# A change to a kernel

A Trainium2 kernel in Tile. Each change is traced through the code before it is run; then its result is given, and at the end why.

## The inputs

The reference program's inputs, by name, type and shape:

~~~text
x: float32 [64, 32, 256]
ctx_512: float32 [64, 257, 64]
L0_xattn_Wq: float32 [256, 256]
L0_xattn_Wkv_expand: float32 [512, 64]
L0_xattn_Wout: float32 [256, 256]
L0_attn_g_norm: float32 [256]
L0_attn_Wq: float32 [256, 2048]
L0_attn_Wkv: float32 [256, 256]
L0_attn_Wout: float32 [2048, 256]
L0_attn_g_out: float32 [256]
L0_ffn_Wr: float32 [16, 256]
L0_ffn_br: float32 [16]
L0_ffn_W1: float32 [1024, 256]
L0_ffn_W2: float32 [256, 1024]
L1_xattn_Wq: float32 [2048, 256]
L1_xattn_w_kc_q: float32 [16, 128, 192]
L1_xattn_w_kc_kv: float32 [16, 128, 64]
L1_xattn_W_qr: float32 [16, 192, 64]
L1_xattn_W_kr: float32 [16, 64, 64]
L1_xattn_Wo: float32 [256, 2048]
L1_attn_Wq: float32 [16, 256, 16]
L1_attn_bq: float32 [16, 16]
L1_attn_Wk: float32 [4, 256, 16]
L1_attn_bk: float32 [4, 16]
L1_attn_Wv: float32 [4, 256, 16]
L1_attn_bv: float32 [4, 16]
L1_ffn_router_w: float32 [256, 8]
L1_ffn_gate_w: float32 [8, 256, 512]
L1_ffn_up_w: float32 [8, 256, 512]
L1_ffn_down_w: float32 [8, 512, 256]
~~~

## The kernel

This version passes the check below. Parts that the changes do not touch are left out, as marked.

~~~python
from contextlib import ExitStack
import concourse.bass as bass
import concourse.tile as tile
from concourse import mybir
from concourse._compat import with_exitstack
F32 = mybir.dt.float32
AF = mybir.ActivationFunctionType
ALU = mybir.AluOpType
AX = mybir.AxisListType
PSUM = bass.MemoryType.PSUM
P = 128
B, S, D = 64, 32, 256
NT = B * S // P
NG = NT // 4
KC = D // P
NKV, DC = 257, 64
# ... lines 17 to 20 left out
DP = D + 4
# ... lines 22 to 29 left out
def bc(ap, axis, n):
    shape = list(ap.shape)
    shape.insert(axis, n)
    return ap.unsqueeze(axis).to_broadcast(shape)
@with_exitstack
def perceiver_kernel(ctx: ExitStack, tc: tile.TileContext, a: dict, out: bass.AP):
    nc = tc.nc
    const = ctx.enter_context(tc.tile_pool(name="const", bufs=1))
# ... lines 38 to 67 left out
    for o in range(KC):
        nc.sync.dma_start(
            a_kv[0:DC, o * P : (o + 1) * P].rearrange("p (r z) -> p r z", r=4),
# ... lines 71 to 74 left out
    def load_ctxa(g):
        src_ = a["ctxa"].rearrange("d (t c) -> d t c", c=P)[:, 4 * g : 4 * g + 4, :]
        nc.sync.dma_start(ctxa[0:DC, 4 * g : 4 * g + 4, :], src_)
        nc.sync.dma_start(ctxa[DC:P, 4 * g : 4 * g + 4, 0:64], src_[:, :, 64:P])
# ... lines 79 to 92 left out
    ident = cst[:, C_ID : C_ID + P]
    blk = cst[:, C_BLK : C_BLK + P]
    m8 = cst[:, C_M8 : C_M8 + 8]
    m4 = cst[:, C_M4 : C_M4 + 4]
    caus = cst[:, C_CAUS : C_CAUS + S]
    desc = cst[:, C_DESC : C_DESC + 16]
    pad = const.tile([P, DP], F32, name="pad")
    def write_pad(n_):
        nc.vector.memset(pad, 0.0)
        nc.vector.memset(pad[:, D : D + 1], 2.0 * B * S)
        r0 = n_ * NE * P
        nc.sync.dma_start(
            srt[r0 : r0 + NE * P].rearrange("(j p) c -> p j c", p=P), bc(pad, 1, NE)
# ... lines 106 to 115 left out
    def rstd_of(mv, n, name, power=False):
        if power:
            rs = sm(f"lnr_{name}", [P, n])
            nc.gpsimd.tensor_scalar(rs, mv[:, :, 1], EPS, None, ALU.add)
            nc.gpsimd.tensor_tensor(rs, rs, mhalf[:, 0:n], ALU.pow)
            return rs
        ve = sm(f"lnv_{name}", [P, n])
        nc.vector.tensor_scalar_add(ve, mv[:, :, 1], EPS)
        sd = sm(f"lns_{name}", [P, n])
        nc.scalar.activation(sd, ve, AF.Sqrt)
        rs = sm(f"lnr_{name}", [P, n])
        nc.vector.reciprocal(rs, sd)
        return rs
# ... lines 129 to 134 left out
    def ln_scale(mv, name, twice=False, power=False):
        rs = rstd_of(mv, 4, name, power)
        if twice:
            v2 = sm(f"lnw_{name}", [P, 4, 2])
            nc.vector.tensor_tensor(v2[:, :, 1], mv[:, :, 1], rs, ALU.mult)
            nc.vector.tensor_tensor(v2[:, :, 1], v2[:, :, 1], rs, ALU.mult)
            rs2 = rstd_of(v2, 4, f"{name}b", power)
            nc.vector.tensor_tensor(rs2, rs2, rs, ALU.mult)
            rs = rs2
        sh = sm(f"lnh_{name}", [P, 4])
        nc.vector.scalar_tensor_tensor(sh, mv[:, :, 0], -1.0, rs, ALU.mult, ALU.mult)
        return rs, sh
    def ln_out(x_, rs, sh, i, name, act=False):
        y = xnp.tile([P, D], F32, tag="xn", name=f"xn_{name}_{i}")
        if act:
            nc.scalar.activation(
                y, x_, AF.Identity, scale=rs[:, i : i + 1], bias=sh[:, i : i + 1]
            )
        else:
            nc.vector.scalar_tensor_tensor(
                y,
                x_,
                rs[:, i : i + 1],
                sh[:, i : i + 1].to_broadcast([P, D]),
                ALU.mult,
                ALU.add,
            )
        return y
    def ln_group(g, name, twice=False, act=False, power=False, sign=None):
# ... lines 164 to 166 left out
        rs, sh = ln_scale(mv, f"{name}{g}", twice, power)
        return [ln_out(xs[4 * g + i], rs, sh, i, f"{name}{g}", act) for i in range(4)]
    def norm(g, part, name, mvs, lat):
        if g >= NG:
            return
        two = range(2 * (part % 2), 2 * (part % 2) + 2)
# ... lines 173 to 177 left out
        else:
            if part == 2:
                mv, rs = mvs[g]
                sh = sm(f"lnh_{name}{g}", [P, 4])
                nc.vector.scalar_tensor_tensor(sh, mv[:, :, 0], -1.0, rs, ALU.mult, ALU.mult)
                mvs[g] = rs, sh
# ... lines 184 to 186 left out
    def transposed(xn, ps, g, name, gain=None):
        xT = xtp.tile([P, KC, 512], F32, tag="xT", name=f"xT_{name}{g}")
        for k in range(KC):
            tp = ps.tile([P, 512], F32, tag="mm", name=f"tp_{name}{g}_{k}")
            for i in range(4):
                nc.tensor.transpose(
                    tp[:, i * P : (i + 1) * P], xn[i][:, k * P : (k + 1) * P], ident
                )
            if gain is None:
                nc.scalar.copy(xT[:, k, :], tp)
# ... lines 197 to 199 left out
    def transposed_part(xn, xT, ps, k, name, tag="mm"):
        tp = ps.tile([P, 512], F32, tag=tag, name=f"tp_{name}_{k}")
        for i in range(4):
            nc.tensor.transpose(tp[:, i * P : (i + 1) * P], xn[i][:, k * P : (k + 1) * P], ident)
        nc.scalar.copy(xT[:, k, :], tp)
    def softmax_rows(s_ps, t, work, name):
        s = work.tile([P, NH, S], F32, tag="s", name=f"s_{name}{t}")
        nc.vector.scalar_tensor_tensor(
# ... lines 208 to 210 left out
            bc(caus4, 1, 4),
            ALU.mult,
            ALU.add,
        )
        mx = sm(f"mx_{name}{t}", [P, NH])
        nc.vector.tensor_reduce(mx, s, AX.X, ALU.max)
        nc.gpsimd.tensor_tensor(s, s, bc(mx, 2, S), ALU.subtract)
        return s
    def heads_on_partitions(s, ps, t, work, name):
        pt = ps.tile([P, 512], F32, tag="PT", name=f"ptp_{name}{t}")
        sf = s.rearrange("p h k -> p (h k)")
        for c in range(4):
            nc.tensor.transpose(pt[:, c * P : (c + 1) * P], sf[:, c * P : (c + 1) * P], ident)
        pT = work.tile([P, 4, P], F32, tag="pT", name=f"pT_{name}{t}")
        nc.scalar.copy(pT.rearrange("p c q -> p (c q)"), pt)
        return pT
    mask2 = const.tile([P, 2], F32, name="mask2")
    nc.vector.tensor_reduce(
        mask2, m8.rearrange("p (r w) -> p w r", r=4), AX.X, ALU.add
    )
    caus4 = const.tile([P, P], F32, name="caus4")
    nc.vector.tensor_copy(caus4.rearrange("p (h k) -> p h k", h=4), bc(caus, 1, 4))
# ... lines 233 to 239 left out
    def scores(s_ps, qT, kd, i):
        for o in range(KC):
            for j in range(4):
                for r in range(4):
                    rs = slice(32 * r, 32 * r + 32)
                    nc.tensor.matmul(
                        s_ps[j * S : (j + 1) * S, r, o * 64 : (o + 1) * 64],
                        qT[rs, o, i * P + j * S : i * P + (j + 1) * S],
                        kd[rs, o % kd.shape[1], 4 * i + j].rearrange("p w k -> p (w k)"),
                        start=True,
                        stop=True,
                        tile_position=(32 * r, 32 * j),
# ... lines 252 to 264 left out
    def keys_of(g, ps, part):
# ... lines 266 to 269 left out
        for i in range(2 * part, 2 * part + 2):
# ... lines 271 to 279 left out
            nc.scalar.copy(kv[:, i, :], kv_ps)
# ... lines 281 to 290 left out
    def turn_keys(g, ps):
        kv = keys[g]
        kT_ps = ps.tile([P, 512], F32, tag="mm", name=f"kTp{g}")
        for i in range(4):
            nc.tensor.transpose(kT_ps[:, i * P : (i + 1) * P], kv[:, i, :P], ident)
# ... lines 296 to 298 left out
    with tc.tile_pool(name="wA", bufs=2) as work, tc.tile_pool(
        name="psA", bufs=1, space=PSUM
    ) as ps1, tc.tile_pool(
        name="psA2", bufs=2, space=PSUM
    ) as ps2, tc.manual_schedule(engines={mybir.EngineType.PE}):
# ... lines 304 to 311 left out
        feats, sc, vals, turned, ctxo = {}, {}, {}, {}, {}
        def group(g, part):
            if g >= NG:
                return
            if g not in feats:
                qT = work.tile([P, KC, 512], F32, tag="qT", name=f"qTa{g}")
                kd = work.tile([P, KC, 16, 2, S], F32, tag="kd", name=f"kda{g}")
                feats[g] = [qT, kd, None]
            if part == 0:
                feats[g][2] = transposed(lat.pop(g), ps2, g, "a")
            qT, kd, xT = feats[g]
            for o in range(KC):
                osl = slice(o * P, (o + 1) * P)
                if part == 1:
# ... lines 326 to 330 left out
                    nc.scalar.copy(qT[:, o, :], q_ps)
                if part == 2:
                    k_ps = ps2.tile([P, 512], F32, tag="mm", name=f"ka{g}_{o}")
                    nc.tensor.matmul(
                        k_ps,
                        a_kv[0:DC, osl],
                        ctxa[0:DC, 4 * g : 4 * g + 4, :],
# ... lines 338 to 347 left out
        def score(t):
            g, i = divmod(t, 4)
            qT, kd, _ = feats[g]
            s_ps = ps1.tile([P, 4, 512], F32, tag="S", name=f"S_a{t}")
# ... lines 352 to 355 left out
        def share(t):
            s = sc[t]
            su = sm(f"su_a{t}", [P, NH])
            nc.vector.tensor_reduce(su, s, AX.X, ALU.add)
            ri = sm(f"ri_a{t}", [P, NH])
            nc.vector.reciprocal(ri, su)
            nc.gpsimd.tensor_tensor(s, s, bc(ri, 2, S), ALU.mult)
            if t < 2:
                load_x(2 + t, su)
        def values(t):
            vd = vals[t] = work.tile([P, 4, 4, 4, NH], F32, tag="vd", name=f"vda{t}", bufs=3)
            v_ps = [ps2.tile([P, 512], F32, tag="mm", name=f"va{t}_{z}") for z in range(2)]
            for jj in range(2):
                for z in range(2):
                    zs = slice(64 * z, 64 * z + 64)
                    for r in range(4):
                        nc.tensor.matmul(
                            v_ps[z][32 * r : 32 * r + 32, jj * D : (jj + 1) * D],
                            ctxa[zs, t, jj * S : (jj + 1) * S],
                            a_kv[zs, D : 2 * D],
                            start=True,
                            stop=True,
                            tile_position=(64 * z, 32 * r),
                        )
            for z in range(2):
                for jj in range(2):
                    nc.vector.tensor_tensor(
                        vd[:, 2 * z + jj],
                        v_ps[z][:, jj * D : (jj + 1) * D].rearrange(
                            "p (c h d) -> p c h d", c=4, h=4
                        ),
                        bc(bc(m4, 2, 16), 1, 4),
                        ALU.mult,
                    )
        def gather(t):
            pT, vd = turned.pop(t), vals.pop(t)
            o_ps = ps1.tile([P, KC, P], F32, tag="o", name=f"oa{t}")
# ... lines 393 to 403 left out
            nc.scalar.copy(oT, o_ps)
# ... lines 405 to 417 left out
        def project(t):
            oT = ctxo.pop(t)
            y_ps = ps1.tile([P, D], F32, tag="o", name=f"ya{t}")
# ... lines 421 to 434 left out
        values(0)
# ... lines 436 to 445 left out
        for t in range(NT + 2):
# ... lines 447 to 450 left out
            if t + 1 < NT:
                values(t + 1)
            if t < NT:
                turned[t] = heads_on_partitions(sc.pop(t), ps1, t, work, "a")
# ... lines 455 to 469 left out
    def choose_turn(g, ps, work):
        xn = choice[g]
        xT = choice[g] = work.tile([P, KC, 512], F32, tag="xTr", name=f"xTr{g}", bufs=1)
        for k in range(KC):
            tp = ps.tile([P, 512], F32, tag="mm", name=f"tpr{g}_{k}")
            for i in range(4):
                nc.tensor.transpose(
                    tp[:, i * P : (i + 1) * P], xn[i][:, k * P : (k + 1) * P], ident
                )
            nc.scalar.copy(xT[:, k, :], tp)
        return xT
    def choose_blocks(g, ps, work):
# ... lines 482 to 493 left out
        nc.vector.tensor_tensor(lg, l_ps, bc(vec[:, V_BR : V_BR + 16], 1, 4), ALU.add)
        mx = sm(f"mxc_{g}", [P, 4])
        nc.vector.tensor_reduce(mx, lg, AX.X, ALU.max)
        nc.vector.tensor_tensor(lg, lg, bc(mx, 2, 16), ALU.subtract)
        nc.scalar.activation(lg, lg, AF.Exp)
        su = sm(f"suc_{g}", [P, 4])
        nc.vector.tensor_reduce(su, lg, AX.X, ALU.add)
        ri = sm(f"ric_{g}", [P, 4])
        nc.vector.reciprocal(ri, su)
        nc.vector.tensor_tensor(lg, lg, bc(ri, 2, 16), ALU.mult)
        mask = work.tile([P, 4, 16], F32, tag="mask", name=f"maskc{g}", bufs=1)
        choice[g] = lg, mx, mask
    def choose_best(g, work, rounds):
        lg, mx, mask = choice[g]
        for r in rounds:
            nc.vector.tensor_reduce(mx, lg, AX.X, ALU.max)
            eq = work.tile([P, 4, 16], F32, tag="eq", name=f"eqc{g}_{r}", bufs=1)
            nc.vector.tensor_tensor(eq, lg, bc(mx, 2, 16), ALU.is_equal)
            nc.vector.tensor_tensor(eq, eq, bc(desc, 1, 4), ALU.mult)
            m2 = sm(f"m2c_{g}_{r}", [P, 4])
            nc.vector.tensor_reduce(m2, eq, AX.X, ALU.max)
            one = mask
            if r:
                one = work.tile([P, 4, 16], F32, tag="one", name=f"onec{g}_{r}", bufs=1)
            nc.vector.tensor_tensor(one, eq, bc(m2, 2, 16), ALU.is_equal)
            if r < 3:
                nc.vector.scalar_tensor_tensor(lg, one, -2.0, lg, ALU.mult, ALU.add)
            if r:
                nc.vector.tensor_add(mask, mask, one)
    def choose_store(g, ps, work):
        mask = choice.pop(g)[2]
        mT_ps = ps.tile([16, 512], F32, tag="mm", name=f"mTp{g}")
        for i in range(4):
            nc.tensor.transpose(mT_ps[:, i * P : (i + 1) * P], mask[:, i, :], ident)
# ... lines 528 to 569 left out
        for name, (pattern, mult, n) in COUNTS.items():
# ... lines 571 to 580 left out
        one = const.tile([P, P], F32, name="one")
# ... lines 582 to 587 left out
    ctd = dram.tile([DC, B, NKV], F32, name="ctd")
    nad = dram.tile([P, B, 2, DC], F32, name="nad")
    lkd = dram.tile([B, DC], F32, name="lkd")
# ... lines 591 to 594 left out
    for name, col in (("cosN", C_COSN), ("sinN", C_SINN)):
        tab = const.tile([P, 2, DC], F32, name=name)
        for c, p0, r, k0, n_k in RUNS:
            nc.sync.dma_start(
                tab[p0 : p0 + n_k, c, :],
                a["consts"][k0 : k0 + n_k, col + r * DC : col + (r + 1) * DC],
# ... lines 601 to 604 left out
    def fetch(t, work):
# ... lines 606 to 612 left out
        na = work.tile([P, 4, 2, DC], F32, tag="rna", name=f"rna{t}", bufs=1)
# ... lines 614 to 617 left out
    def rotate(t, work):
        ct, rt, na = fetched.pop(t)
        nt = work.tile([P, 4, 2, DC], F32, tag="rnt", name=f"rnt{t}", bufs=1)
        mul = nc.gpsimd.tensor_tensor
        mul(ct, ct, bc(cosT, 1, 2), ALU.mult)
        mul(rt, rt, bc(sinT, 1, 2), ALU.mult)
        mul(ct, ct, rt, ALU.add)
# ... lines 625 to 628 left out
        mul(nt[:, :, :, 0:32], na[:, :, :, 32:64], bc(sinN[:, :, 0:32], 1, 4), ALU.mult)
        mul(nt[:, :, :, 32:64], na[:, :, :, 0:32], bc(sinN[:, :, 32:64], 1, 4), ALU.mult)
        mul(na, na, bc(cosN, 1, 4), ALU.mult)
        mul(na, na, nt, ALU.add)
        nc.sync.dma_start(nad[:, 4 * t : 4 * t + 4], na)
    with tc.tile_pool(name="wB", bufs=2) as work, tc.tile_pool(
        name="psB", bufs=1, space=PSUM
    ) as ps1, tc.tile_pool(name="psB2", bufs=2, space=PSUM) as ps2, tc.manual_schedule(
# ... lines 637 to 642 left out
    ):
        def rotate_last():
            lk, lsw, lco, lsi = (
                work.tile([B, DC], F32, name=f"last{z}", bufs=1) for z in range(4)
# ... lines 647 to 651 left out
            for tab, col in ((lco, C_COSN), (lsi, C_SINN)):
                nc.sync.dma_start(
                    tab,
                    a["consts"][LAST : LAST + 1, col + 2 * DC : col + 3 * DC].to_broadcast([B, DC]),
# ... lines 656 to 658 left out
            nc.gpsimd.tensor_tensor(lk, lk, lsw, ALU.add)
# ... lines 660 to 665 left out
        def query_part(n_):
# ... lines 667 to 685 left out
            hsl = slice(2 * h2, 2 * h2 + 2)
            nc.scalar.copy(qT[:, hsl, :], q_ps)
# ... lines 688 to 696 left out
        def similar(t):
# ... lines 698 to 700 left out
            s_ps = ps1.tile([P, 512], F32, tag="S", name=f"Sb{t}")
            ss_ps = ps1.tile([P, 512], F32, tag="W", name=f"ssb{t}", bufs=4)
# ... lines 703 to 729 left out
        def share(t):
            pT = sims[t]
            den = ps1.tile([P, 512], F32, tag="W", name=f"denb{t}", bufs=4)
# ... lines 733 to 736 left out
        def gather(t):
# ... lines 738 to 740 left out
            av = [ps1.tile([P, 512], F32, tag="W", name=f"avb{t}_{j}", bufs=4) for j in range(4)]
            for j in range(4):
                jsl = slice(j * S, (j + 1) * S)
                nc.tensor.matmul(av[j], kv[jsl, i, P:], pT[jsl, :], start=True, stop=True)
            for j in range(4):
                jsl = slice(j * S, (j + 1) * S)
# ... lines 747 to 749 left out
                else:
                    nc.scalar.copy(oT[:, :, jsl], avr)
        def project(t):
            oT = ctxo.pop(t)
            y_ps = outs[t] = ps1.tile([P, D], F32, tag="y", name=f"yb{t}")
# ... lines 755 to 760 left out
        def norm_stats(t):
            mv = sm(f"lnm_bo{t}", [P, 1, 2])
            stats(mv[:, 0, :], outs[t], f"bo{t}")
            ve = sm(f"lnv_bo{t}", [P, 1])
            nc.vector.tensor_scalar_add(ve, mv[:, :, 1], EPS)
            sd = sm(f"lns_bo{t}", [P, 1])
            nc.scalar.activation(sd, ve, AF.Sqrt)
            outs[t] = outs[t], mv, sd
        def norm_out(t):
            y_ps, mv, sd = outs.pop(t)
            rs = sm(f"lnr_bo{t}", [P, 1])
            nc.vector.reciprocal(rs, sd)
# ... lines 773 to 776 left out
            nc.vector.tensor_scalar(yn, y_ps, mv[:, 0, 0:1], rs, ALU.subtract, ALU.mult)
            nc.gpsimd.tensor_tensor(yn, yn, vec[:, V_GOUT : V_GOUT + D], ALU.mult)
            nc.gpsimd.tensor_tensor(xs[t], xs[t], yn, ALU.add)
        def load_c(z):
            for dst, key, n_ in ((c_1, "c_w1T", KC), (c_2, "c_w2T", 8)):
                src = a[key].rearrange("(k p) o -> p k o", p=P)
                h = slice(z * n_ // 2, (z + 1) * n_ // 2)
# ... lines 784 to 895 left out
    with tc.tile_pool(name="wC", bufs=2) as work, tc.tile_pool(
# ... lines 897 to 899 left out
    ):
# ... lines 901 to 906 left out
        d_kr = weight(wdp, "d_kr", [DC, NH, DC])
        nc.sync.dma_start(d_kr, a["d_kr"])
        d_rt = []
        for z in range(2):
            d_rt.append(weight(wdp, f"d_rt{z}", [DC, 8, 192]))
            nc.sync.dma_start(d_rt[z], a["d_rt"][:, 8 * z : 8 * z + 8, :])
        d_c = weight(wdp, "d_c", [P, NH, DC])
        nc.sync.dma_start(d_c, a["d_c"])
        m = w1.tile([P, KC, NH * DC], F32, name="d_m")
        n = w1.tile([P, NH // 2, D], F32, name="d_n")
        t1 = w1.tile([P, 2, NH, DC], F32, tag="t1", name="d_t1")[0:96]
        t2 = work.tile([P, NH, DC], F32, name="d_t2", bufs=1)
        zs, lkb, lkT = d_q[:, 0:8, :], d_q[:, 8, 0:P], d_q[:, 8, P:D]
        def chain_1(z, c):
            p_ps = ps2.tile([96, 8, DC], F32, tag="w", name=f"t1p{z}_{c}")
# ... lines 922 to 930 left out
        def chain_2(z):
            p_ps = ps2.tile([P, 8, DC], F32, tag="w", name=f"t2p{z}")
# ... lines 933 to 942 left out
        def chain_m(z, k):
            p_ps = ps2.tile([P, 8, DC], F32, tag="w", name=f"mp{z}_{k}")
# ... lines 945 to 952 left out
            nc.scalar.copy(m[:, k, z * 512 : (z + 1) * 512], p_ps.rearrange("p h d -> p (h d)"))
        def chain_n(r2):
# ... lines 955 to 965 left out
            nc.scalar.copy(n[:, 2 * r2 : 2 * r2 + 2, :], p_ps)
        def last_load():
            nc.vector.memset(lkb, 0.0)
            for hh in range(2):
                nc.sync.dma_start(lkb[hh * B : hh * B + B, hh * DC : hh * DC + DC], lkd)
        def last_turn():
            p_ps = ps2.tile([P, P], F32, tag="w", name="lkp")
            nc.tensor.transpose(p_ps, lkb, ident)
            nc.scalar.copy(lkT, p_ps)
        def last_out(r2):
# ... lines 976 to 980 left out
            nc.scalar.copy(zs[:, 2 * r2 : 2 * r2 + 2, :], p_ps)
# ... lines 982 to 996 left out
        def d_queries(gh, r2, ps, tag):
# ... lines 998 to 1010 left out
            nc.scalar.copy(
# ... lines 1012 to 1021 left out
        rot0 = d_context(
            0, w1.tile([P, 4, NKV], F32, name="ct_d0"), w1.tile([P, 4, 2, DC], F32, name="na_d0")
# ... lines 1024 to 1064 left out
    with mbw, wd1:
        wd.close()
        wc.close()
        wep = ctx.enter_context(tc.tile_pool(name="wep", bufs=1, side="right"))
        with tc.tile_pool(name="wD", bufs=2) as work, tc.tile_pool(
            name="psD", bufs=1, space=PSUM
        ) as ps1, tc.tile_pool(
            name="psD2", bufs=2, space=PSUM
        ) as ps2, tc.manual_schedule(engines={mybir.EngineType.PE}):
            we0 = ctx.enter_context(ExitStack())
            e_w = we0.enter_context(tc.tile_pool(name="wE0", bufs=2, side="right"))
            feats = {}
# ... lines 1077 to 1079 left out
            def e_values():
                for vd_ in vd:
                    nc.gpsimd.tensor_copy(vd_[:, 0, 0, 0, 0:1], lately["p"])
                    nc.gpsimd.memset(vd_, 0.0)
                    nc.gpsimd.tensor_copy(
                        vd_.rearrange("p j c h d -> p (j c) h d")[:, :, :, NH], bc(m4, 1, 16)
                    )
            def e_bias(t):
                x4 = xs[t].rearrange("p (c h d) -> p c h d", c=4, h=4)
                bv = vec[:, V_BV : V_BV + DC].rearrange("p (c d) -> p c d", c=4)
                nc.gpsimd.tensor_tensor(x4, x4, bc(bv, 2, 4), ALU.add)
            def e_group_start(g):
                feats[g] = (
# ... lines 1093 to 1096 left out
            def e_features(g, part, o, ps, tag="mm"):
                qT, kd, xT = feats[g]
# ... lines 1099 to 1134 left out
            nc.vector.tensor_reduce(of4, ident.rearrange("p (z k) -> p z k", k=4), AX.X, ALU.add)
            nc.vector.tensor_reduce(
                maskj, of4.rearrange("p (r j) -> p j r", r=4)[:, 0:4], AX.X, ALU.add
# ... lines 1138 to 1142 left out
            def last_part(t, o_ps):
                for r in range(4):
                    rs = slice(32 * r, 32 * r + 32)
                    nc.tensor.matmul(
                        o_ps[rs, 1, 0:S],
                        plast[t % 3][rs, :],
                        ident[rs, rs],
                        start=True,
                        stop=True,
                        tile_position=(32 * r, 32 * r),
                    )
                lastT[t] = work.tile([P, 4, S], F32, tag="lT", name=f"lT{t}")
                nc.vector.tensor_tensor(
                    lastT[t], bc(o_ps[:, 1, 0:S], 1, 4), bc(maskj, 2, S), ALU.mult
                )
            def rotated(t):
                last_keys(t)
                rot[t] = d_context(
                    t,
                    work.tile([P, 4, NKV], F32, tag="ct", name=f"ct{t}", bufs=3),
                    work.tile([P, 4, 2, DC], F32, tag="na", name=f"na{t}", bufs=3),
                )
            def query_part(gh, r2):
                if r2 == 0:
                    queries[gh] = work.tile([P, 8, 8, S], F32, tag="qT", name=f"qTd{gh}")
                d_queries(gh, r2, ps1, "mm")
            def score(b):
# ... lines 1170 to 1172 left out
                for u in range(2):
                    s_ps = ps2.tile([P, 2, 512], F32, tag="S", name=f"Sd{b}_{u}")
                    for hh in range(2):
                        hs = slice(64 * hh, 64 * hh + 64)
# ... lines 1177 to 1184 left out
                    nc.vector.tensor_reduce(nm, s_ps[:, :, :NKV], AX.X, ALU.max, negate=True)
# ... lines 1186 to 1197 left out
                    nc.vector.tensor_tensor(pp, pp, bc(rd, 2, NKV), ALU.mult)
# ... lines 1199 to 1206 left out
            def turn(b):
                pT = work.tile([P, 2, 512], F32, tag="pT", name=f"pTd{b}")
                for c in range(2):
                    pt = ps2.tile([P, 512], F32, tag="PT", name=f"pt{b}_{c}")
                    for u in range(2):
                        for hh in range(2):
                            nc.tensor.transpose(
                                pt[:, hh * 256 + u * P : hh * 256 + u * P + P],
                                probs[b][:, u, hh, c * P : (c + 1) * P],
                                ident,
                            )
                    if c == 0 or b % 4 > 0:
                        nc.scalar.copy(pT[:, c, :], pt)
                    else:
                        nc.vector.tensor_copy(pT[:, c, :], pt)
                o_ps = ps1.tile([P, 2, 256], F32, tag="o", name=f"od{b}")
# ... lines 1223 to 1244 left out
            def project(t):
                co = ctxo.pop(t)
                y_ps = ps1.tile([P, D], F32, tag="mm", name=f"yd{t}")
# ... lines 1248 to 1263 left out
            for g in range(1, NG):
# ... lines 1265 to 1268 left out
                def half(k, g=g):
                    if k == 0:
                        latT[g] = xtp.tile([P, KC, 512], F32, tag="xT", name=f"xT_d{g}")
                    transposed_part(lat[g], latT[g], ps1, k, f"d{g}")
# ... lines 1273 to 1280 left out
            for z, b_ in enumerate((51, 55, 56, 58, 59)):
                steps[b_] = lambda z=z: (
                    transposed_part(lat["e"], feats[0][2], ps1, z, "e0")
                    if z < KC
                    else e_features(0, z // KC, z % KC, ps1)
                )
            for b in range(NB + 2):
# ... lines 1288 to 1301 left out
                elif b == NB:
                    last_part(NT - 1, ps1.tile([P, 2, 256], F32, tag="o", name="odl"))
                if b == 40:
                    nc.gpsimd.tensor_tensor(e_bk, bc(e_b[:, 1], 2, 2), bc(mask2, 1, KC), ALU.mult)
                if b == 16:
# ... lines 1307 to 1330 left out
                    e_v = wep.tile([P, KC, DC], F32, name="e_v")
                    nc.sync.dma_start(e_v, a["e_wv"].rearrange("(k p) o -> p k o", p=P))
# ... lines 1333 to 1367 left out
    def route_scale(ts):
# ... lines 1369 to 1371 left out
        rs = rstd_of(mv, n_, f"f{ts[0]}", True)
        nc.gpsimd.tensor_copy(sc2[:, :n_, 0], rs)
        nc.gpsimd.tensor_tensor(rs, rs, mv[:, :, 0], ALU.mult)
        nc.gpsimd.tensor_scalar(sc2[:, :n_, 1], rs, -1.0, None, ALU.mult)
# ... lines 1376 to 1385 left out
    def route_turn(ts, work, ps, tags):
# ... lines 1387 to 1391 left out
        for k0 in range(0, KC, ks):
            tp = ps.tile([P, ks, n_ * P], F32, tag=tags[k0], name=f"tpf{ts[0]}_{k0}")
            for k in range(ks):
                for i in range(n_):
                    nc.tensor.transpose(
                        tp[:, k, i * P : (i + 1) * P],
                        xn[i][:, (k0 + k) * P : (k0 + k + 1) * P],
                        ident,
                    )
            nc.scalar.copy(xT[:, k0 : k0 + ks, :], tp)
    def route(ts, ps, tag):
# ... lines 1403 to 1419 left out
        nc.vector.tensor_reduce(mx, rt, AX.X, ALU.max)
        nc.vector.tensor_tensor(rt, rt, bc(mx, 2, NE), ALU.is_equal)
        nc.vector.tensor_tensor(rt, rt, bc(desc[:, 0:NE], 1, n_), ALU.mult)
        m2 = sm(f"m2f_{t0}", [P, n_])
        nc.vector.tensor_reduce(m2, rt, AX.X, ALU.max)
        nc.vector.tensor_tensor(oh[:, t0 : t0 + n_, :], rt, bc(m2, 2, NE), ALU.is_equal)
# ... lines 1426 to 1428 left out
    def places(ts, ps, tag):
        n_ = len(ts)
        gs = slice(ts[0], ts[0] + n_)
# ... lines 1432 to 1439 left out
        nc.vector.tensor_tensor(
            sl, rank.rearrange("p (t e) -> p t e", e=NE), bc(base, 1, n_), ALU.add
# ... lines 1442 to 1444 left out
        nc.vector.tensor_reduce(slf, sl, AX.X, ALU.add)
# ... lines 1446 to 1458 left out
    EARLY = (10, 12, 14, NT)
    FIRST = [0] + [(P * n_ - NE * (P - 1) + P - 1) // P for n_ in EARLY[:3]] + [NS]
    def give_out(n_tok, ps, tag):
        last, z = n_tok == NT, EARLY.index(n_tok)
        n = FIRST[z + 1] - FIRST[z]
        cnt = ps.tile([P, NE], F32, tag=tag, name=f"cnt{n_tok}")
        nc.tensor.matmul(cnt, one, cum[:, n_tok, :], start=True, stop=True)
        n_t = w1.tile([P, NE, NT], F32, tag="n_t", name=f"n_t{n_tok}")
        nc.vector.tensor_tensor(
            n_t, bc(cnt, 2, NT), bc(n128 if last else n128e, 1, NE), ALU.is_gt
        )
        left = w1.tile([P, NE], F32, tag="left", name=f"left{n_tok}")
        nc.vector.tensor_reduce(left, n_t, AX.X, ALU.add)
        if n_tok > EARLY[0]:
            nc.vector.tensor_sub(left, left, done)
        upto = w1.tile([P, NE], F32, tag="upto", name=f"upto{n_tok}")
        nc.vector.tensor_tensor_scan(upto, one[:, 0:NE], left, 0.0, ALU.mult, ALU.add)
        L = NE - 1
        te = w1.tile([P, n, L], F32, tag="te", name=f"te{n_tok}")
        nc.vector.tensor_tensor(
            te, bc(ntile[:, 0:n], 2, L), bc(upto[:, 0:L], 1, n), ALU.is_ge
        )
        tef = w1.tile([P, n], F32, tag="tef", name=f"tef{n_tok}")
        nc.vector.tensor_reduce(tef, te, AX.X, ALU.add)
        tei = w1.tile([P, n], I32, name=f"tei{n_tok}")
        nc.vector.tensor_scalar_mul(tef, tef, float(FE))
        nc.vector.tensor_copy(tei, tef)
        step = w1.tile([P, L], F32, tag="step", name=f"step{n_tok}")
        nc.vector.tensor_scalar(step, left[:, 0:L], -1.0, float(NT), ALU.mult, ALU.add)
        if n_tok > EARLY[0]:
            nc.vector.tensor_sub(step, step, done[:, 0:L])
            nc.vector.tensor_add(step, step, done[:, 1:NE])
        nc.vector.tensor_tensor(te, te, bc(step, 1, n), ALU.mult)
        row = w1.tile([P, n], F32, tag="row", name=f"row{n_tok}")
        nc.vector.tensor_reduce(row, te, AX.X, ALU.add)
        nc.vector.tensor_add(row, row, ntile[:, 0:n])
        if n_tok > EARLY[0]:
            nc.vector.tensor_scalar(row, row, done[:, 0:1], float(P), ALU.add, ALU.mult)
        else:
            nc.vector.tensor_scalar_mul(row, row, float(P))
        rowi = w1.tile([P, n], I32, name=f"rowi{n_tok}")
        nc.vector.tensor_copy(rowi, row)
        if not last:
            nc.vector.tensor_scalar(upto, upto, float(n), 0.0, ALU.subtract, ALU.max)
            nc.vector.tensor_sub(left, left, upto)
            nc.vector.tensor_scalar_max(left, left, 0.0)
            nc.vector.tensor_add(done, done, left)
        return rowi, tei
    with tc.tile_pool(name="wE", bufs=2) as work, tc.tile_pool(
        name="psE", bufs=1, space=PSUM
    ) as ps1, tc.manual_schedule(
        engines={
            mybir.EngineType.PE,
            mybir.EngineType.DVE,
            mybir.EngineType.Activation,
        }
    ):
        ps2 = ps1
        s_banks = ExitStack()
        ps_s = s_banks.enter_context(tc.tile_pool(name="psES", bufs=1, space=PSUM))
        sc, turned, mvs = {}, {}, {}
        lat[1] = lat["e1"]
        def group(g, part):
            if g >= NG or part == 3:
                return []
            if part == 0:
                e_group_start(g)
                return [
                    lambda k=k: transposed_part(lat[g], feats[g][2], ps2, k, f"e{g}")
                    for k in range(KC)
                ]
            return [lambda o=o: e_features(g, part, o, ps2) for o in range(KC)]
        def bias(g, part):
            for i in range(2 * part, 2 * part + 2):
                e_bias(4 * g + i)
        def score(t):
            g, i = divmod(t, 4)
            qT, kd, xT = feats[g]
            s_ps = ps_s.tile([P, 4, 512], F32, tag="S", name=f"S_e{t}")
            scores(s_ps, qT, kd, i)
# ... lines 1539 to 1558 stand in the diff
                dst = vd[t % 3][rs].rearrange("p j c h d -> p (j c) h d")[:, :, r, :NH]
                src = v_ps[rs].rearrange("p j (c d) -> p (j c) d", c=4)
                if r == 0:
                    nc.vector.tensor_copy(dst, src)
                else:
                    nc.scalar.copy(dst, src)
        def gather(t):
            pT = turned.pop(t)
            o_ps = ps1.tile([P, NH, NH + 1], F32, tag="o", name=f"oe{t}")
            for c in range(4):
                for j in range(4):
                    nc.tensor.matmul(
                        o_ps[j * S : (j + 1) * S, 4 * c : 4 * c + 4, :],
                        pT[:, c, j * S : (j + 1) * S],
                        vd[t % 3][:, j, c].rearrange("p h d -> p (h d)"),
                        start=True,
                        stop=True,
                    )
            ri = sm(f"ri_e{t}", [P, NH])
            nc.vector.reciprocal(ri, o_ps[:, :, NH])
            on = work.tile([P, D], F32, tag="on", name=f"one{t}", bufs=1)
            nc.vector.tensor_tensor(
                on.rearrange("p (h d) -> p h d", h=NH), o_ps[:, :, :NH], bc(ri, 2, 16), ALU.mult
            )
            nc.gpsimd.tensor_tensor(xs[t], xs[t], on, ALU.add)
        R = ROUTED
        steps_n = {6: R[0], 8: R[1], 10: R[2], 11: R[3], 13: R[4]}
        steps_r = {7: R[0], 9: R[1], 11: R[2], 12: R[3], 14: R[4]}
        steps_p = {8: R[0], 10: R[1], 11: R[2], 12: R[3], 14: R[4]}
        sends = {9: (0, 1), 10: (2, 3), 11: (4, 5), 12: (6, 7), 13: (8, 9)}
        def router_parts(t):
            fns = []
            if t in steps_r:
                fns.append(lambda: route(steps_r[t], ps2, "mm"))
            if t in (11, 12, 14):
                fns += 2 * [lambda: None]
            if t in steps_p:
                fns.append(lambda: places(steps_p[t], ps2, "mm"))
            return fns
        landed = mybir.DependencyInfo(mybir.DependencyClass.Sync, mybir.DependencyReason.DATA)
        rows_of, made = {}, {}
        table = {}
        def give(n_tok, ps, tag):
            table[EARLY.index(n_tok)] = give_out(n_tok, ps, tag)
        def level(j):
            return sum(j >= f for f in FIRST[1:4])
        def load_rows(j):
            z = level(j)
            rowi = table[z][0]
            r = work.tile([P, DP], F32, tag="r", name=f"r{j}", bufs=7)
            row = nc.sync.value_load(
                rowi[0:1, j - FIRST[z] : j - FIRST[z] + 1], min_val=0, max_val=NR - P
            )
            ld = nc.sync.dma_start(r, srt[bass.ds(row, P), :]).ins
            for d in sent:
                tc.add_manual_dep(ld, d.name, landed, reason="rows of any token")
            loads.append(ld)
            rows_of[j] = [r]
        def rows_norm(j):
            r = rows_of[j][0]
            xn = work.tile([P, D], F32, tag="xn", name=f"xns{j}")
            nc.vector.tensor_scalar(
                xn, r[:, :D], r[:, D + 2 : D + 3], r[:, D + 3 : D + 4], ALU.mult, ALU.add
            )
            ti = work.tile([P, 1], mybir.dt.uint32, tag="ti", name=f"ti{j}", bufs=4)
            nc.vector.tensor_copy(ti, r[:, D : D + 1])
            rows_of[j] += [ti, xn]
        def rows_turn(j):
            xn = rows_of[j].pop()
            tp = ps1.tile([P, KC, P], F32, tag=next(banks["a"]), name=f"tps{j}")
            for k in range(KC):
                nc.tensor.transpose(tp[:, k, :], xn[:, k * P : (k + 1) * P], ident)
            xT = work.tile([P, KC, P], F32, tag="xTs", name=f"xTs{j}")
            nc.scalar.copy(xT, tp)
            rows_of[j].append(xT)
# ... lines 1634 to 1639 stand in the diff
        score(1)
        power(0)
        place_values(0, v_ps.pop(0))
        for o in range(KC):
            e_features(1, 1, o, ps1, ("mm", "o")[o])
        for t in range(NT - 1):
            parts = group(t // 4 + 1, t % 4) if t > 1 else []
# ... lines 1647 to 1652 stand in the diff
            if t in steps_n and t % 4 > 0:
                route_norm(steps_n[t])
            for t_ in sends.get(t, ())[:1]:
                send(t_)
            for fn in parts[:1]:
                fn()
            if t > 0:
                gather(t - 1)
            load_piece()
            for t_ in sends.get(t, ())[1:]:
                send(t_)
            for fn in parts[1:2]:
# ... lines 1665 to 1671 stand in the diff
            turned[t] = heads_on_partitions(sc.pop(t), ps1, t, work, "e")
            for fn in parts[3:]:
                fn()
            if t in steps_n:
                route_turn(steps_n[t], work, ps2, ("mm", "o"))
            place_values(t + 1, v_ps.pop(t + 1))
            load_piece()
            norm(t // 4 + 2, t % 4, "e", mvs, lat)
            if t % 4 in (0, 3) and 0 < (t + 1) // 4 < NG - 1:
                bias((t + 1) // 4 + 1, t % 4 == 0)
            if 0 < t:
                route_stats(t - 1)
            load_piece()
            if t == EARLY[0] + 3:
                for j in range(FIRST[1]):
                    load_rows(j)
        s_banks.close()
        ps_gu = s_banks.enter_context(tc.tile_pool(name="psF", bufs=2, space=PSUM))
        banks = {"a": iter(("v", "PT") * 99), "b": iter(("mm", "o") * 99)}
        def gate_up(j, z, xT, off):
            pp = ps_gu.tile([P, 512], F32, tag="gu"[z], name=f"{'gu'[z]}s{j}")
            for k in range(KC):
                nc.tensor.matmul(
                    pp,
                    xT[:, k, :],
                    fw[:, bass.ds(off + (z * 1024 + k * 512), 512)],
                    start=(k == 0),
                    stop=(k == KC - 1),
                )
            return pp
        def turn_hidden(j, h):
            tp = ps1.tile([P, 4, P], F32, tag=next(banks["a"]), name=f"tph{j}")
            for c in range(4):
                nc.tensor.transpose(tp[:, c, :], h[:, c * P : (c + 1) * P], ident)
            hT = work.tile([P, 4, P], F32, tag="pT", name=f"hTs{j}")
            nc.vector.tensor_copy(hT, tp)
            return hT
        def down(j, r, ti, off, hT):
            y_ps = ps1.tile([P, D], F32, tag=next(banks["b"]), name=f"ys{j}")
            for c in range(4):
                nc.tensor.matmul(
                    y_ps,
                    hT[:, c, :],
                    fw[:, bass.ds(off + (2048 + c * D), D)],
                    start=(c == 0),
                    stop=(c == 3),
                )
            o = work.tile([P, D], F32, tag="o", name=f"os{j}", bufs=3)
            nc.vector.scalar_tensor_tensor(
                o, y_ps, r[:, D + 1 : D + 2], r[:, :D], ALU.mult, ALU.add
            )
            nc.gpsimd.indirect_dma_start(
                out=out,
                out_offset=bass.IndirectOffsetOnAxis(ap=ti, axis=0),
                in_=o,
                in_offset=None,
                bounds_check=B * S - 1,
                oob_is_err=False,
            )
        p12, p14 = ROUTED[-2], ROUTED[-1]
        def mm():
            return ps1, next(banks["b"])
        def loads_to(j):
            for j_ in range(len(rows_of) + len(gone), min(j, NS)):
                load_rows(j_)
        def norms_to(j):
            for j_ in range(len(normed), min(j, NS)):
                normed.append(j_)
                rows_norm(j_)
        gone, normed = [], []
        def gate(j):
            z = level(j)
            off = nc.tensor.value_load(
                table[z][1][0:1, j - FIRST[z] : j - FIRST[z] + 1],
                min_val=0,
                max_val=(NE - 1) * FE,
            )
            made[j] = [off, gate_up(j, 0, rows_of[j][2], off)]
        def up(j):
            made[j].append(gate_up(j, 1, rows_of[j][2], made[j][0]))
# ... lines 1752 to 1765 left out
        turned[NT - 1] = heads_on_partitions(sc.pop(NT - 1), ps1, NT - 1, work, "e")
# ... lines 1767 to 1817 left out
def _constants(np):
# ... lines 1819 to 1827 left out
    inv = f(1.0) / np.power(f(10000.0), np.arange(0, DC, 2, dtype=f) / f(DC), dtype=f)
# ... lines 1829 to 1831 left out
    sin[:, : DC // 2] *= -1
# ... lines 1833 to 1835 left out
    pad = np.zeros((1, DC), f)
    c[:86, C_COSN : C_COSN + 192] = np.concatenate([cos, pad]).reshape(86, 192)
    c[:86, C_SINN : C_SINN + 192] = np.concatenate([sin, pad]).reshape(86, 192)
# ... lines 1839 to 1843 left out
def kernel(**inputs):
# ... lines 1845 to 1854 left out
    vecs[:, V_BV : V_BV + DC] = i["L1_attn_bv"].reshape(1, DC)
# ... lines 1856 to 1858 left out
    ctxn = np.zeros((B, NKV + 1, DC), dt)
    ctxn[:, :NKV] = ctx
    arrays = {
# ... lines 1862 to 1865 left out
        "ctxa": ctx[:, :S, :].transpose(2, 0, 1).reshape(DC, B * S),
# ... lines 1867 to 1884 left out
        "e_wk": i["L1_attn_Wk"].transpose(1, 0, 2).reshape(D, DC),
        "e_wv": i["L1_attn_Wv"].transpose(1, 0, 2).reshape(D, DC),
# ... lines 1887 to 1901 left out
~~~

## The check

Each version is built for the chip and then run in the instruction-level simulator with its race detector on. The run must end, and the outputs must be finite and agree with the reference within bounds. A version can fail by a data race, a semaphore race, a deadlock, NaN or inf, wrong values, a read of memory that it has not written, or a refusal by the build. The simulator fills memory that was never written with NaN and refuses most reads of bytes that still belong to an earlier tile. Tile gives a tile its slot at its first write; tiles of one tag take their slots in the order in which the code first writes them, while other ready work may be reordered; a deadlock over slots is found when the kernel is built.

## Change 1, to the kernel above

~~~diff
--- before.py
+++ after.py
@@ -1539,20 +1539,35 @@
             sc[t] = softmax_rows(s_ps, t, work, "e")
         def power(t):
             nc.scalar.activation(sc[t], sc[t], AF.Exp)
+        to4 = pad[:, 0:P].rearrange("p (r k) -> p r k", r=4)
+        nc.vector.tensor_reduce(
+            to4[:, 0, :], ident.rearrange("p (j k) -> p k j", j=4), AX.X, ALU.add
+        )
+        for r in range(1, 4):
+            nc.vector.tensor_copy(to4[:, r, :], to4[:, 0, :])
         def values(t):
             g, i = divmod(t, 4)
-            v_ps = ps1.tile([P, 4, DC], F32, tag="v", name=f"ve{t}")
-            for j in range(4):
-                for k in range(KC):
-                    for r in range(4):
-                        nc.tensor.matmul(
-                            v_ps[32 * r : 32 * r + 32, j, :],
-                            feats[g][2][:, k, i * P + j * S : i * P + (j + 1) * S],
-                            e_v[:, k, :],
-                            start=(k == 0),
-                            stop=(k == KC - 1),
-                        )
-            return v_ps
+            v_ps = ps1.tile([P, 8, DC], F32, tag="v", name=f"ve{t}")
+            for k in range(KC):
+                nc.tensor.matmul(
+                    v_ps[:, 4, :],
+                    feats[g][2][:, k, i * P : (i + 1) * P],
+                    e_v[:, k, :],
+                    start=(k == 0),
+                    stop=(k == KC - 1),
+                )
+            vs = work.tile([P, 4, DC], F32, tag="vs", name=f"vs{t}", bufs=1)
+            nc.vector.tensor_tensor(vs, bc(v_ps[:, 4, :], 1, 4), bc(m4, 2, DC), ALU.mult)
+            return v_ps, vs
+        def copies(v_ps, vs):
+            nc.tensor.matmul(
+                v_ps[:, 0:4, :].rearrange("p j d -> p (j d)"),
+                to4.rearrange("p r k -> p (r k)"),
+                vs.rearrange("p j d -> p (j d)"),
+                start=True,
+                stop=True,
+            )
+            return v_ps[:, 0:4, :]
         def place_values(t, v_ps):
             for r in range(4):
                 rs = slice(32 * r, 32 * r + 32)
@@ -1634,6 +1649,7 @@
         v_ps = {}
         score(0)
         v_ps[0] = values(0)
+        v_ps[0] = copies(*v_ps[0])
         e_group_start(1)
         for k in range(KC):
             transposed_part(lat[1], feats[1][2], ps1, k, "e1", ("mm", "o")[k])
@@ -1647,6 +1663,7 @@
             parts += router_parts(t)
             if t == EARLY[0] + 3:
                 parts += 3 * [lambda: None] + [lambda: give(EARLY[0], ps2, "mm")]
+            v_ps[t + 1] = values(t + 1)
             if t > 0:
                 score(t + 1)
             load_piece()
@@ -1665,7 +1682,7 @@
                 fn()
             if t in steps_n and t % 4 == 0:
                 route_norm(steps_n[t])
-            v_ps[t + 1] = values(t + 1)
+            v_ps[t + 1] = copies(*v_ps[t + 1])
             for fn in parts[2:3]:
                 fn()
             power(t + 1)
~~~

### Trace

1. The hunks in order.
   - Hunk 1 adds `to4`, a view of columns 0 to 127 of the const tile `pad`, with one reduction and three copies on the Vector engine.
   - It rewrites `values`: the PSUM tile of tag "v" grows from [P, 4, 64] to [P, 8, 64], two full-width matmuls fill block 4, and a new SBUF tile of tag "vs" (bufs=1) takes a masked product.
   - It adds `copies`, one matmul from `to4` and `vs` into blocks 0 to 3 of the same PSUM tile.
   - Hunk 2 calls `copies` directly after `values(0)`.
   - Hunk 3 puts `values(t + 1)` at the top of trip t, before `score(t + 1)`.
   - Hunk 4 puts `copies` where `values(t + 1)` stood.

2. What does `to4` hold? `ident.rearrange("p (j k) -> p k j", j=4)` summed over j gives to4[p, 0, k] = 1 where p % 32 == k, else 0. The range 1 to 3 copies that block to r = 1, 2, 3. All 128 columns are written before any matmul reads them. Input and output are F32 in SBUF, so no low-precision sum arises.

3. Is `m4` the mask that `vs` needs? Its data are built in unseen lines, but two printed uses fix it. In phase A the product with `bc(bc(m4, 2, 16), 1, 4)` keeps head h of a chunk on row block r = h, matching the (h k) order of `heads_on_partitions`. In `e_values`, `bc(m4, 1, 16)` fills the denominator column, which needs ones. So m4[p, j] = 1 where p // 32 == j.

4. Does the product give the old value? After the two matmuls, v_ps[p, 4, d] is the value of token p of tile t. Then vs[p, j, d] is that value where p // 32 == j, zero elsewhere. `copies` yields out[(r, k), (j, d)] as the sum over p with p % 32 == k, which leaves only p = 32j + k. The old code took columns i*P + j*S + k for row 32r + k, the same token. For r = 2, k = 5, j = 3 both give token 101. The values agree.

5. Are the operands legal? `vs` is a Vector product with one PSUM input, `v_ps[:, 4, :]`, and one SBUF input, `m4`; the Trainium skill's PSUM page allows at most one PSUM tensor input. `bc(v_ps[:, 4, :], 1, 4)` is [P, 4, 64] and `bc(m4, 2, DC)` is [P, 4, 64]. The matmul in `copies` has a 128-column stationary operand and 256 moving columns. The PSUM tile is 8 * 64 * 4 = 2048 bytes, exactly one bank, and the old one was padded to a bank, so the bank count stays.

6. Two groups share that bank: can the second start damage the first? The matmuls over k write columns 256 to 319, k = 0 with start, k = 1 without. Nothing else writes this tile between them. `copies` starts later and writes columns 0 to 255. A `first_mm` clears bits, not data, over the bank, as the Trainium skill's PSUM page states, and block 4 is complete by then and never accumulated onto again.

7. Can the Vector read of block 4 meet the write of `copies` in the same bank? The matmul reads `vs`, which is the output of the very instruction that reads block 4, so it waits for that instruction to complete. In `place_values` the r = 0 copy is on Vector and the others on Scalar, on separate quadrants, after the `copies` matmul through the data dependency.

8. Does the early `values` wait for a slot that frees later? Preamble: `values(0)`, `copies`, later `place_values(0, v_ps.pop(0))`; that is the last read of tile 0. Trip 0 then begins with `values(1)`. Trip 7 begins with `values(8)`, and tile 7 was last read by `place_values(7, ...)` near the end of trip 6. Trip 14 begins with `values(15)`; tile 14 was read in trip 13. Every release lies earlier in the order fixed for PE, DVE and Activation. The only other printed use of "v" is `banks["a"]`, set up after the loop.

9. `vs` has one slot. `vs` of t + 1 overwrites `vs` of t, whose only reader is `copies` of t, one trip earlier. Within a trip PE issues values, score, gather, copies; DVE issues `vs` and then the softmax product. `vs` needs only the values matmuls, so no cycle forms.

10. Does the earlier `values` read features not yet made? It reads `feats[g][2]` with g = (t + 1) // 4. Trip 3 needs group 1, transposed in the preamble. Trip 7 needs group 2, whose `transposed_part` pair runs as parts of trip 4. Trip 11 needs group 3, made in trip 8. Trip 14 also reads group 3. In each case the writes precede the read, and reads moved earlier only release the tile sooner.

11. What becomes of the return type? Between the two calls `v_ps[t + 1]` is a pair, which only `copies(*v_ps[t + 1])` consumes. `place_values` then gets `v_ps[:, 0:4, :]`; `v_ps[rs]` is [32, 4, 64], and the rearrange to (j c) d merges strides 64 and 16 with c = 4, as before. Nothing printed reads the pair as a tile.

12. Who else uses `pad`? `write_pad` zeroes it, sets column D and sends it to `srt`. A send still in flight is a read of `pad`, which Tile orders before the reduction's write. Column D = 256 is outside 0 to 127. The calls of `write_pad` are in left-out lines; a call after the reduction would zero `to4` and make values zero. The printed lines of the phase E loop contain none, and the padding must be in `srt` before `send(0)` in trip 9, which suits an earlier phase.

13. Space: `vs` adds 4 * 64 * 4 = 1024 bytes per partition in "wE", and `to4` adds none. The total cannot be formed from the printed lines, so a small refusal risk stays.

14. Weighing: algebra, slot order, bank use and the moved reads all close. The riskiest new access is the matmul's read of `to4` inside `pad`; it is closed for the printed code by the reduction and the three copies ahead of `score(0)`, and stays exposed only to an unseen late `write_pad`. Second is the 1 KiB of `vs`. The forecast is a pass.

Verdict before the run: it passes the check (chance of passing: 77 in 100).

### Result

The version passed the check.

## Why change 1 passed

A near version failed with a data race:

~~~text
PsumBankConflict: PSUM bank conflict (core 0): PE WRITE(ve0_9410) and the earlier PE WRITE(ve0_9410) both use PSUM bank 0, partitions 0-31, and nothing orders them: the earlier instruction is PE instruction #3852 and engine PE is only synchronized with PE instructions through #3851. PSUM collision: two Tensor Engine matmuls from different row tiles (stationary operands at SBUF partitions 0 and 32, tiling mode 32x128) write the same PSUM bank quadrant (partitions 0-127 and 0-127) without ordering. The PE array runs different row tiles of one tiling mode concurrently; on trn2 this is NRT error 1004 (PSUM_COLLISION) at 4 or more fp32 columns per matmul and silently wrong sums at 1-2 columns.
[cut]
~~~

From that version to this one:

~~~diff
--- before.py
+++ after.py
@@ -1540,5 +1540,5 @@
         def power(t):
             nc.scalar.activation(sc[t], sc[t], AF.Exp)
-        to4 = work.tile([P, 4, S], F32, name="to4", bufs=1)
+        to4 = pad[:, 0:P].rearrange("p (r k) -> p r k", r=4)
         nc.vector.tensor_reduce(
             to4[:, 0, :], ident.rearrange("p (j k) -> p k j", j=4), AX.X, ALU.add
@@ -1557,18 +1557,15 @@
                     stop=(k == KC - 1),
                 )
-            vs = work.tile([P, DC], F32, tag="vs", name=f"vs{t}")
-            nc.scalar.copy(vs, v_ps[:, 4, :])
+            vs = work.tile([P, 4, DC], F32, tag="vs", name=f"vs{t}", bufs=1)
+            nc.vector.tensor_tensor(vs, bc(v_ps[:, 4, :], 1, 4), bc(m4, 2, DC), ALU.mult)
             return v_ps, vs
         def copies(v_ps, vs):
-            for j in range(4):
-                rs = slice(32 * j, 32 * j + 32)
-                nc.tensor.matmul(
-                    v_ps[:, j, :],
-                    to4[rs].rearrange("p r k -> p (r k)"),
-                    vs[rs],
-                    start=True,
-                    stop=True,
-                    tile_position=(32 * j, 0),
-                )
+            nc.tensor.matmul(
+                v_ps[:, 0:4, :].rearrange("p j d -> p (j d)"),
+                to4.rearrange("p r k -> p (r k)"),
+                vs.rearrange("p j d -> p (j d)"),
+                start=True,
+                stop=True,
+            )
             return v_ps[:, 0:4, :]
         def place_values(t, v_ps):
@@ -1667,8 +1664,8 @@
             if t == EARLY[0] + 3:
                 parts += 3 * [lambda: None] + [lambda: give(EARLY[0], ps2, "mm")]
+            v_ps[t + 1] = values(t + 1)
             if t > 0:
                 score(t + 1)
             load_piece()
-            v_ps[t + 1] = values(t + 1)
             if t in steps_n and t % 4 > 0:
                 route_norm(steps_n[t])
~~~

The riskiest place is how `copies` writes the products of its four 32-row blocks into one PSUM bank. The near version ran a loop over j with `tile_position=(32 * j, 0)`. Each matmul took `vs[rs]` from a different row tile and wrote all 128 partitions of `v_ps[:, j, :]`. All four blocks lie in one 2 KiB bank (8 * 64 * 4 = 2048 bytes).

The message names this pair: writes to `ve0_9410` from stationary operands at SBUF partitions 0 and 32, so j = 0 and j = 1, in bank 0, unordered. Disjoint columns do not help. The deciding rule stands in the message and in the Trainium skill's PSUM page: different row tiles may not access one bank at once. Tile orders two TensorE instructions only by queue.

The passing version moves the row selection to the Vector engine, `nc.vector.tensor_tensor(vs, bc(v_ps[:, 4, :], 1, 4), bc(m4, 2, DC), ALU.mult)`. It then issues a single matmul over all 128 rows into `v_ps[:, 0:4, :]`, so no second row tile exists. The two earlier matmuls also use all 128 rows, and `copies` waits for them through `vs`. The old `values` was safe too: every matmul used 128 rows, and their array tiles differed only in output partitions, that is, column tiles. The simulator pass itself proves nothing about the chip.

The trace in hindsight. The forecast was right. Steps 4 to 7 decided it: the single 128-row matmul gives the same values, and its dependency on `vs` orders it after the Vector read. One gap remains: the trace never asked whether two row tiles meet in the bank, though the 128-row operands of `copies` exclude it; step 5 records only the 128 stationary columns, which the near version had too, and step 14 ranked `to4` inside `pad` first. Step 3 rested on unseen constants inferred from printed uses, step 12 on unseen `write_pad` calls and step 13 on an unformed space total. The pass settles these for this program: no late `write_pad` spoils `to4`, `m4` is the needed mask, and the 1024 bytes of `vs` fit.

To carry over. When a matmul is split by source rows or merged back, check whether pieces from different row tiles write the same PSUM bank and quadrant, even in disjoint columns; a masked operand and one full-row matmul avoid the pair.
